# A change to a kernel

A Trainium2 kernel in raw Bass. Each change is traced through the code before it is run; then its result is given, and at the end why.

## The inputs

The reference program's inputs, by name, type and shape:

~~~text
x: float32 [3125, 256]
src: int32 [50000]
dst: int32 [50000]
edge_attr_2: float32 [50000, 2]
L0_gnn_W_forward: float32 [64, 256]
L0_gnn_W_reverse: float32 [64, 256]
L0_gnn_attn_forward: float32 [1, 4, 64]
L0_mix_Wq: float32 [4, 256, 256]
L0_mix_Wk: float32 [4, 256, 256]
L0_mix_Wv: float32 [4, 256, 256]
L0_mix_Wo: float32 [4, 256, 256]
L0_mix_bo: float32 [4, 256]
L0_mix_ln1_g: float32 [4, 256]
L0_mix_ln1_b: float32 [4, 256]
L0_mix_W1: float32 [4, 256, 1024]
L0_mix_b1: float32 [4, 1024]
L0_mix_W2: float32 [4, 1024, 256]
L0_mix_b2: float32 [4, 256]
L0_mix_ln2_g: float32 [4, 256]
L0_mix_ln2_b: float32 [4, 256]
L0_ffn_gate_w: float32 [256, 8]
L0_ffn_gate_b: float32 [8]
L0_ffn_W1: float32 [8, 256, 512]
L0_ffn_b1: float32 [8, 512]
L0_ffn_W2: float32 [8, 512, 256]
L0_ffn_b2: float32 [8, 256]
L1_gnn_weight: float32 [512, 256]
L1_gnn_bias: float32 [256]
L1_mix_w_qkv: float32 [256, 768]
L1_mix_b_qkv: float32 [768]
L1_mix_kln_g: float32 [32]
L1_mix_kln_b: float32 [32]
L1_mix_vln_g: float32 [32]
L1_mix_vln_b: float32 [32]
L1_mix_w1: float32 [256, 256]
L1_mix_b1: float32 [256]
L1_mix_w2: float32 [256, 256]
L1_mix_b2: float32 [256]
L1_ffn_Wr: float32 [256, 8]
L1_ffn_br: float32 [8]
L1_ffn_W1: float32 [8, 256, 256]
L1_ffn_b1: float32 [8, 256]
L1_ffn_g1: float32 [8, 256]
L1_ffn_be1: float32 [8, 256]
L1_ffn_m1: float32 [8, 256]
L1_ffn_v1: float32 [8, 256]
L1_ffn_W2: float32 [8, 256, 256]
L1_ffn_b2: float32 [8, 256]
L1_ffn_g2: float32 [8, 256]
L1_ffn_be2: float32 [8, 256]
L1_ffn_m2: float32 [8, 256]
L1_ffn_v2: float32 [8, 256]
L1_ffn_Wo: float32 [8, 256, 256]
L1_ffn_bo: float32 [8, 256]
~~~

## The kernel

This version passes the check below. Parts that the changes do not touch are left out, as marked.

~~~python
from contextlib import ExitStack, contextmanager
import concourse.bass as bass
from concourse import mybir
F32 = mybir.dt.float32
R32 = mybir.dt.float32r
I32 = mybir.dt.int32
ALU = mybir.AluOpType
ACT = mybir.ActivationFunctionType
AX = mybir.AxisListType
P = 128
D = 256
H = D // P
N = 3125
TP = 125
NT = N // TP
GT = 5
NG = NT // GT
TS = TP + 1
E = 50000
CH = 128
NCH = 400
RW = 100
RR = NCH // RW
CG = 10
NCG = NCH // CG
GC = CG // 2
PR = CG // 2
NPR = NCH // 2
W = 48
WS = 128
NW = 25
NP = NW * WS
MH = 4
# ... lines 34 to 39 left out
    def __call__(self, instruction, by=1):
# ... lines 41 to 62 left out
NL = 4
# ... lines 64 to 78 left out
UG = RR
UB = 2
# ... lines 81 to 87 left out
NUN = 32
UT = 2 * P
F_RET = F_MOE + NUN * MT
# ... lines 91 to 97 left out
NGR = (E + UG * CH - 1) // (UG * CH)
NGP = 60
NGA = NGR - NGP
W_KV = NGA - 2 * NG
NB_LOW = 2
LOW = NB_LOW * GT * TP
HALVES = (tuple(range(NB_LOW, NG)), tuple(range(NB_LOW)))
# ... lines 105 to 108 left out
NMA = 2 * NE * len(HALVES[0])
W_FIRST = [m for m, (e, g, u) in enumerate(UNIT_LIST) if g == UNIT_LIST[0 if m < NMA else NMA][1] and u == 0]
Y_TAB = Y_EXP + 2 * NUN
# ... lines 112 to 118 left out
def build(nc, ctx, a, out):
    def sem(name):
        return ctx.enter_context(nc.semaphore(name))
    def sb(name, shape, dt=F32, scope=ctx):
        return scope.enter_context(nc.sbuf_tensor(name, shape, dt))
# ... lines 124 to 126 left out
    table1 = dram("table1", (N, 2 * D))
    table2 = dram("table2", (N, D))
    yslots = dram("yslots", (NUN * UT, D))
    spill = dram("spill", (NCG, P, CG * MW))
# ... lines 131 to 136 left out
    srcT = sb("srcT", [P, NCH + 2 * CG], I32)
    relT = sb("relT", [P, NCH + UC])
    restT = sb("restT", [P, NCH])
    base_i = sb("base_i", [1, NPR], I32)
# ... lines 141 to 189 left out
    pg = ctx.enter_context(nc.psum_tensor("pg", [P, 1, 512], F32))
# ... lines 191 to 193 left out
    gat = sb("gat", [P, 2, GC, TW], F32, sg)
    m1 = sb("m1", [P, GC, MW], F32, sg)
    m2 = sb("m2", [P, 2, GC, MW], F32, sg)
# ... lines 197 to 311 left out
    b1u = sb("b1u", [P, NUN, MT], F32, s6m)
    tabi = sb("tabi", [P, 2 * NUN], I32, s6m)
    uei = sb("uei", [1, NUN], I32, s6m)
# ... lines 315 to 324 left out
    ue = sb("ue", [P, NUN], F32, s6m)
# ... lines 326 to 331 left out
    oha = sb("oha", [TP, 2, 2, GT, 2 * NUN], F32, s6m)
# ... lines 333 to 356 left out
    x_rows = sb("x_rows", [P, UB, UG, 2 * D], R32, s78)
    idx1 = sb("idx1", [P, UC], I32, s78)
    oh1 = sb("oh1", [P, UB, UG, TP], R32, s78)
# ... lines 360 to 364 left out
    rw = [sb(f"rw{k}", [P, H, D], R32, s7) for k in range(2)]
# ... lines 366 to 411 left out
    t_bank, a_bank, b_bank = pt[:, 0], pt[:, 1], pg[:, 0]
    def weights_of(m):
        e, g, u = UNIT_LIST[m]
        return e if m < NMA else NE + e
    def first_of(m):
        return 0 if m < NMA else NMA
    def last_of(m):
        return NMA - 1 if m < NMA else NM - 1
# ... lines 420 to 422 left out
        if m == first_of(m):
            F_A[m], F = F, F + 2
        if m < last_of(m):
            F_A[m + 1], F = F, F + 2
        F_B[m], F = F, F + 2
        Y_ADDS.append(Y_ADDS[-1] + SUB[UNIT_LIST[m][2]][1])
    R_A, R_B = {}, {}
    F = F_RET
    for m in range(2 * NG):
        if m == 0:
            R_A[m], F = F, F + 2
        if m + 1 < 2 * NG:
            R_A[m + 1], F = F, F + 2
        R_B[m], F = F, F + 2
    def y_head(h):
        return Y_AGG + h + (Y_ADDS[NMA] if h >= NTA else 0)
    def y_unit(m):
        return Y_AGG + (NTA if m < NMA else NT) + Y_ADDS[m]
    def d_done(m):
        return F_FFN1 + 4 + 4 * (m + 1)
    def first_tiles(m):
        return range(SUB[m % 2][1] - 1)
    def last_tile(m):
        return (SUB[m % 2][1] - 1,)
# ... lines 447 to 457 stand in the diff
    C_BIAS = [C_SOFT[0] + 1 + 3 * len(HALVES[0])]
    C_SOFT.append(C_BIAS[0] + len(HALVES[1]) + 1)
    C_BIAS.append(C_SOFT[1] + 1 + 3 * len(HALVES[1]))
    T_BIAS = [0, 1 + 3 * len(HALVES[0])]
    bias_items = [[(k, i) for k in range(len(half)) for i in range(3)] for half in HALVES]
    unit_banks = [[pa[:, i] for i in range(3)], [pt[:, i] for i in range(2)]]
    kv_banks = [pg[:, 0], pb[:, 1]]
    ret_banks = [pg[:, 0], pt[:, 0]]
    s_banks, v_bank = [pb[:, 0], pt[:, 0]], pt[:, 1]
    def win_bank(n):
        return (kv_banks if n < W_KV else ret_banks)[n % 2]
    s = {}
    for n in ("stage x_ld edge_ld w_ld const pool_w dve_w dve_go act_go pe_go "
              "mvr sdr hn_ready t_ps t_hi t_lo y_ps y_used row_st "
              "settle_DVE settle_PE settle_Pool settle_SP settle_Activation gat0 gat1 msg_ready msg_st0 msg_st1 "
              "msg_ld0 msg_ld1 msg_one oh_ready wm_ready ax_ready win_ps win_used "
              "g_ps g_used out_st "
              "up_ps gf_done f_hi f_lo act_used "
              "sm_ld bo_ld b2_ready wq_ld wvo_ld w1_ld w2_ld wq_hi wq_lo bq_go bq_ps bq_ev w1_hi w1_lo b1_ps b1_ready w1b w2_hi w2_lo "
              "n_st n_rs n_ap n_T n_hi n_lo h_st h_rs h_ap h_T h_hi h_lo q_sm q_T q_hi q_lo m_ps m_add "
              "kp_ps k_ev qp_ps q_ev kmax km_T km_red km_d km_go bc_ps k_sub k_corr k_exp q_sub q_exp "
              "t_acc cs_up tn_go tn_T ta_go cx_ps cx_go mo_ps mo_hi mo_lo d_ps d_add "
# ... lines 480 to 486 stand in the diff
    for new, old, value in (("e_ld0", "wq_ld", 128), ("e_ld1", "bo_ld", 128), ("e_ld2", "wvo_ld", 128), ("e_ld3", "sm_ld", 320),
                            ("row2_st0", "row_st", 32 * NG + 16), ("row2_st1", "x_ld", 32), ("x_ld1", "p7_ld", 0), ("x_ld2", "p9_ld", 0),
                            ("x_ld3", "f_ld0", 0), ("x_ld4", "f_ld1", 0), ("be6_ld", "w_ld", 48),
# ... lines 490 to 495 stand in the diff
    block = ctx.enter_context(nc.Block())
    xg = a["x"].rearrange("(g t p) d -> g p t d", g=NG, p=TP)
    og = out.rearrange("(g t p) d -> g p t d", g=NG, p=TP)
    def x_loaded(g):
        return s[f"x_ld{g}"] if g else s["x_ld"]
    def by_rows(dst, src_):
        for rows in (slice(0, 112), slice(112, TP)):
            yield dst[rows], src_[rows]
    def stage_end(eng, n):
        eng.drain().then_inc(s["stage"], 1)
        eng.wait_ge(s["stage"], 5 * n)
    def settle(eng):
        eng.sem_inc(s["settle_" + eng.engine.name], 1)
    def slot_free(t, j):
        return t + (2, 0, 1, 1, 1)[j]
    def hi_lo_products(ps, lhs, rhs, first=True, last=True):
        for n, (l, r) in enumerate(((0, 0), (0, 1), (1, 0))):
            mm = nc.tensor.matmul(ps, lhs(l), rhs(r), start=first and n == 0, stop=last and n == 2)
        return mm
    class Bank:
        def __init__(self, ap):
            self.ap, self.used = ap, None
        def take(self, engine):
# ... lines 519 to 521 left out
    def expert_of(values, u):
        return bass.ds(values[u], 1)
    def unit_experts(engine):
        return [v for i in range(0, NUN, 8) for v in nc.values_load_multi_w_load_instructions(
            uei[0:1, i:i + 8], engines=[engine], min_val=0, max_val=NE - 1,
            skip_runtime_bounds_check_because="stage 6 makes it with a minimum of NE - 1 from sums of comparisons")[1]]
# ... lines 528 to 535 left out
    y_banks = [[pa[:, 0], pa[:, 1]], [pa[:, 2], pg[:, 0]]]
# ... lines 537 to 558 left out
    def _(sp):
# ... lines 560 to 569 left out
        def edge_rows(to, flat, first, n, at=0, size=row, k=1):
            sp.dma_start(to[first:first + n, at * k:(at + size) * k],
                         flat[(first * row + at) * k:((first + n - 1) * row + at + size) * k].rearrange("(p e) -> p e", p=n)
                         ).then_inc(s["edge_ld"], 16)
        def pad_rows(to, flat, k=1):
# ... lines 575 to 607 left out
        for n, name in enumerate(("ln1", "ln2")):
# ... lines 609 to 627 left out
        def store_message(i):
            sp.wait_ge(s["msg_ready"], i + 1)
            sp.dma_start(spill[i // 2][:, i % 2 * GC * MW:(i % 2 + 1) * GC * MW],
# ... lines 631 to 637 left out
        for k, (l, g) in enumerate(slots):
# ... lines 639 to 651 left out
        for b in range(2):
            sp.wait_ge(s[f"msg_st{b}"], 16 * NCG)
# ... lines 654 to 656 left out
        for to, of in by_rows(xin[:, :, :], a["x"].rearrange("(t p) d -> p t d", p=TP)):
            sp.dma_start(to, of).then_inc(s["xin_ld"], 16)
        with sp.Fori(1, NCG // 2) as i:
            for b in range(2):
                sp.wait_ge(s["win_ps"], (i * 2 + b - 1) * PR)
                sp.dma_start(msg[:, b].rearrange("p c f -> p (c f)"),
                             spill[bass.ds(i * 2 + b, 1)].rearrange("o p c -> p (o c)")).then_inc(s[f"msg_ld{b}"], 16)
        with sp.If(rest_flag(sp) == 1):
            sp.wait_ge(s["win_ps"], NPR)
            with sp.Fori(0, NCG) as n:
                sp.wait_ge(s["ra_used"], n + 1)
                sp.dma_start(msg[:, 0].rearrange("p c f -> p (c f)"),
                             spill[bass.ds(n, 1)].rearrange("o p c -> p (o c)")).then_inc(s["ra_ld"], 16)
# ... lines 670 to 687 left out
        for n in range(2):
            for k, name in enumerate(("g", "be", "m", "v", "b")):
# ... lines 690 to 692 left out
        sp.wait_ge(s["tab_go"], past["tab_go"] + 1)
# ... lines 694 to 701 left out
        for u in range(NUN):
            for i in range(2):
                sp.wait_ge(s["yo_go"], past["yo_go"] + 2 * u + i + 1)
                sp.dma_start(yslots[(2 * u + i) * P:(2 * u + i + 1) * P, :], yo[:, i, :]).then_inc(s[f"yo_st{i}"], 16)
            if u + 3 < NUN:
                up_weights(u + 3)
            if u == 0:
# ... lines 709 to 713 left out
                for n, part in enumerate("gb"):
# ... lines 715 to 725 left out
        for t in range(NT):
            sp.wait_ge(s["y_used"], 3 + Y_TAB + t + 1)
            for to, of in by_rows(table1[t * TP:(t + 1) * TP], trow1[:, t % GT, :, :].rearrange("p k d -> p (k d)").bitcast(F32)):
# ... lines 729 to 731 left out
        def expert_loads(w):
            if w:
                sp.wait_ge(s["f_split"], w)
            for k, name in enumerate(("W1", "W2", "Wo")):
# ... lines 736 to 756 left out
    def _(pool):
# ... lines 758 to 785 left out
        def fetch(i):
            if i >= 2:
                pool.wait_ge(s["msg_ready"], i - 1)
            if i >= 1:
                pool.wait_ge(s[f"gat{(i - 1) % 2}"], 16 * GC * ((i - 1) // 2 + 1))
            for c in range(GC):
                pool.indirect_dma_start(out=gat[:, i % 2, c, :], out_offset=None, in_=table0,
                                        in_offset=bass.IndirectOffsetOnAxis(ap=srcT[:, i * GC + c:i * GC + c + 1], axis=0)
# ... lines 794 to 811 left out
        def fetch_next(i):
            if i + 2 < 2 * NCG:
# ... lines 814 to 850 left out
        def weigh_hots(n):
# ... lines 852 to 854 left out
            for at in (slice(0, 4), slice(4, CG)):
                cols = slice(n * CG + at.start, n * CG + at.stop)
                k = at.stop - at.start
                nc.gpsimd.tensor_tensor(ohx[:, n % 2, at, 0:MH - 1, :], ohx[:, n % 2, at, MH:MH + 1, :].to_broadcast([P, k, MH - 1, W]),
                                        ex[:, cols, 0:MH - 1].unsqueeze(3).to_broadcast([P, k, MH - 1, W]),
                                        ALU.mult).then_inc(s["wm_ready"], 1)
        for n in range(NCG):
# ... lines 862 to 881 left out
        for b in range(2):
            pool.wait_ge(s[f"row2_st{b}"], past[f"row2_st{b}"] + 32 * len(range(b, NG, 2)))
        pool.wait_ge(s["tab_go"], past["tab_go"] + 2)
        for u in range(NUN):
            if u >= 2:
                pool.wait_ge(s["xg_T"], past["xg_T"] + u - 1)
            for i in range(2):
                pool.indirect_dma_start(out=xtok[:, u % 2 * 2 + i, :], out_offset=None, in_=table2,
                                        in_offset=bass.IndirectOffsetOnAxis(ap=tabi[:, 2 * u + i:2 * u + i + 1], axis=0)
                                        ).then_inc(s[f"xg_ld{u % 2}"], 16)
            if u == 4:
                pool.wait_ge(s["bn_go"], 1)
                nc.gpsimd.tensor_tensor(bnp[:, :, 3, :], bnp[:, :, 3, :], bnh[:, :, :], ALU.pow).then_inc(s["bn_go"], 1)
        for i in range(2):
            pool.wait_ge(s[f"yo_st{i}"], past[f"yo_st{i}"] + 16 * NUN)
        for t in range(NT):
            if t >= 4:
                pool.wait_ge(s["cg_used"], past["cg_used"] + t - 3)
            for k in range(2):
                pool.indirect_dma_start(out=cg_rows(t, k), out_offset=None, in_=yslots,
                                        in_offset=bass.IndirectOffsetOnAxis(ap=si[:, k * NT + t:k * NT + t + 1], axis=0)
                                        ).then_inc(s[f"cg_ld{t % 4}"], 16)
        with pool.If(rest_flag(pool) == 1):
            for j in range(GT):
                pool.wait_ge(s[f"t1_st{j}"], 32 * NG)
            with pool.Fori(0, NU) as n:
                pool.wait_ge(s["rb_in"], n + 1)
                settle(pool)
                for c in range(UC):
                    pool.indirect_dma_start(out=x_rows[:, 0, c, :].bitcast(F32), out_offset=None, in_=table1,
                                            in_offset=bass.IndirectOffsetOnAxis(ap=idx1[:, c:c + 1], axis=0)
# ... lines 913 to 926 stand in the diff
            nc.gpsimd.tensor_tensor(ssr[:, t:t + 1], ss[:, t:t + 1], w_half[:, :], ALU.pow).then_inc(s["row_go"], 1)
        def row_root(h):
            t = TILES[h]
            pool.wait_ge(s["mvr"], Q_FFN1 + h + 1)
            me.link(pool, nc.gpsimd.tensor_tensor(w_rs[:, t:t + 1], w_ve[:, t:t + 1], w_half[:, :], ALU.pow))
            nc.gpsimd.tensor_tensor(w_nr[:, t:t + 1], w_nm[:, t:t + 1], w_rs[:, t:t + 1], ALU.mult).then_inc(s["sdr"], 1)
        def head_roots(first, end):
            for n in range(first, end + 2):
                if n - 2 >= first:
                    row_root(n - 2)
                if n < end:
                    out_root(n)
        for j in range(GT):
            pool.wait_ge(s[f"t1_st{j}"], 32 * NG)
        fetch_groups(range(NGA + UB))
        pool.wait_ge(s["act_used"], F_FFN1 + 4)
        for b in be5:
            me(nc.gpsimd.memset(b[:, :, :], 0.0))
        me(nc.gpsimd.memset(w_half[:, :], -0.5))
        me.join(pool)
        pool.nop().then_inc(s["const"], 1)
        head_roots(0, NTA)
        fetch_groups(range(NGA + UB, NGR))
# ... lines 950 to 952 left out
    def _(pe):
# ... lines 954 to 985 left out
        def turn_edges(r):
            pe.wait_ge(s["dve_go"], 3 + r)
            for k, rows in enumerate((srcf[:, r], relf[:, r], restf[:, r], attr_r[:, r, :, 0])):
# ... lines 989 to 992 left out
        def turn_bases():
            pe.wait_ge(s["dve_go"], 3 + RR)
            nc.tensor.matmul(pg[0:TP, 0, 0:RW], ones[0:RW, 0:TP], g_diag[:, :], start=True, stop=True)
            nc.tensor.transpose(pg[0:1, 0, P:P + RW], g_slot[:, :], ident[0:RW, 0:RW])
# ... lines 997 to 1024 left out
        def down(F, f, tiles, rhs, first, last, banks=unit_banks[0]):
# ... lines 1026 to 1088 left out
        def spread_max(l, g, ring):
            G = group(l, g)
            pe.wait_ge(s["km_go"], G + 1)
            nc.tensor.matmul(ring.take(pe)[0:TP, 0:D], ones[:, 0:TP], cm[:, :, :].rearrange("p h c -> p (h c)"),
                             start=True, stop=True).then_inc(s["bc_ps"], 1)
# ... lines 1094 to 1131 left out
        def keep_warm(count, bank=0):
# ... lines 1133 to 1284 left out
        for n in range(NCG):
            b = n % 2
            pe.wait_ge(s["msg_one"], n + 1)
            for q in range(PR):
                pe.wait_ge(s["wm_ready"], 2 * n + (1 if q < 2 else 2))
                pe.wait_ge(s["ax_ready"], n * PR + q + 1)
                if n:
                    pe.wait_ge(s["win_used"], (n - 1) * PR + q + 1)
# ... lines 1293 to 1295 left out
                last.then_inc(s["win_ps"], 1)
        with pe.If(rest_flag(pe) == 1):
            pe.wait_ge(s["win_used"], NPR)
            with pe.Fori(0, NCG * NW) as w:
                for c in range(CG):
# ... lines 1301 to 1303 left out
                    nc.tensor.matmul(pg[0:MF + 1, 0, 0:WS], msg[:, 0, c, 0:MF + 1], ohs[:, :],
# ... lines 1305 to 1314 left out
        def x_cols(g, u, k, r):
            first, n = SUB[u]
            return xT[r][:, bass.ds(g, 1) if not isinstance(g, int) else slice(g, g + 1), k,
# ... lines 1318 to 1326 left out
        def tile_logits(n):
            g, j = divmod(n, GT)
# ... lines 1329 to 1342 left out
        for g in range(NG):
            pe.wait_ge(s["dve_go"], 9 + RR + g)
            for k in range(2):
                for j in range(GT):
                    last = nc.tensor.matmul(pg[:, 0, 0:2 * NUN], hot_b(g)[0:TP, k, j, :], oha[:, g % 2, k, j, :],
                                            start=g == 0 and k == 0 and j == 0, stop=g == NG - 1 and k == 1 and j == GT - 1)
            last.then_inc(s["pe_go"], 1)
        def x_turn(u):
            pe.wait_ge(s[f"xg_ld{u % 2}"], past[f"xg_ld{u % 2}"] + 32 * (u // 2 + 1))
            if u >= 2:
                pe.wait_ge(s["xg_up"], past["xg_up"] + u - 1)
# ... lines 1354 to 1358 left out
        def expert_up(u, f):
            F = F_MOE + u * MT + f
            pe.wait_ge(s["xg_up"], past["xg_up"] + u + 1)
            pe.wait_ge(s[f"uw_ld{u % 3}"], past[f"uw_ld{u % 3}"] + 16 * (u // 3 + 1))
# ... lines 1363 to 1367 left out
        def expert_down(u, f):
            F = F_MOE + u * MT + f
            pe.wait_ge(s["gf_done"], F + 3)
            if f == 0 and u >= 2:
                pe.wait_ge(s["yo_go"], past["yo_go"] + 2 * (u - 1))
# ... lines 1373 to 1385 left out
        pe.wait_ge(s["tab_go"], past["tab_go"] + 1)
        experts = unit_experts(mybir.EngineType.PE)
        for b in range(4):
            pe.wait_ge(s[f"e_ld{b}"], past[f"e_ld{b}"] + 32)
        pe.wait_ge(s["tab_go"], past["tab_go"] + 2)
# ... lines 1391 to 1393 left out
        for n in range(NUN * MT):
            u, f = divmod(n, MT)
            if n + 1 < NUN * MT:
                expert_up(*divmod(n + 1, MT))
            if f == 2 and u + 2 < NUN:
# ... lines 1399 to 1407 left out
            pe.wait_ge(s["t_hi"], n + 1)
            pe.wait_ge(s["t_lo"], n + 1)
            for h in range(H):
                last = nc.tensor.transpose(pt[:, t % 2, h * P:h * P + TP], hn[:, t % GT, h * P:(h + 1) * P], ident[0:TP, 0:TP])
            last.then_inc(s["t_ps"], 1)
        def table_product(t):
            pe.wait_ge(s["t_lo"], T_L1 + t + 3)
            pe.wait_ge(s["y_used"], Y_TAB + t + 1)
            for h in range(H):
                last = hi_lo_products(pa[0:TP, t % 3, 0:D], lambda l: xT[l][:, t // GT, h, t % GT * TS:t % GT * TS + TP],
                                      lambda r: awx[r][:, h, :], h == 0, h == H - 1)
            last.then_inc(s["y_ps"], 1)
        for g in range(NG):
            for j in range(GT):
                turn_row(g * GT + j)
                if j:
                    table_product(g * GT + j - 1)
            table_product(g * GT + GT - 1)
        with pe.If(rest_flag(pe) == 1):
            with pe.Fori(0, NU * NT) as w:
                for c in range(UC):
                    pe.wait_ge(s["rb_oh"], w * UC + (c + 1))
                    for k in range(2):
# ... lines 1431 to 1448 stand in the diff
                last = hi_lo_products(pa[0:TP, (2 * t + k) % 3, 0:D], lambda l: xT[l][:, t // GT, h, t % GT * TS:t % GT * TS + TP],
                                      lambda r: kvw[r][:, h, k, :], h == 0, h == H - 1)
            last.then_inc(s["y_ps"], 1)
        def kv_sums(t):
            pe.wait_ge(s["kv_ready"], t + 1)
            j = t % GT
            at = {"start": t == 0, "stop": t == NT - 1}
            for h in range(H):
                nc.tensor.matmul(s_banks[h][:, 0:P + 1], kv[:, 4 * j + h, 0:P], kv[:, 4 * j + 2 + h, 0:P + 1], **at)
            nc.tensor.matmul(v_bank[:, 0:D].rearrange("p (h c) -> p h c", h=H), ones[0:TP, :], kv[:, 4 * j + 2:4 * j + 4, 0:P], **at
                             ).then_inc(s["g7"], 1)
        for _ in range(6):
            nc.tensor.matmul(pb[:, 1, 0:P], ones[:, :], ones[:, :], start=True, stop=True)
        pe.wait_ge(s["dve7"], 1)
        pe.wait_ge(s["t_lo"], T_L1 + NT + 2)
        for h in range(H):
            for k in range(H):
                last = nc.tensor.transpose(pt[:, h, k * P:(k + 1) * P], rwf[:, k, h * P:(h + 1) * P], ident[:, :])
        last.then_inc(s["pe7"], 1)
        for n in range(NT + 4):
            if n < NT:
                for k in range(2):
                    kv_product(n, k)
# ... lines 1472 to 1489 left out
        pe.wait_ge(s["win_used"], groups_added(W_KV))
        def ret_a(m):
            g, u = divmod(m, 2)
            for f in range(2):
                up(R_A[m] + f, f, SUB[u][1] * TS, lambda l, k: rw[l][:, k, f * P:(f + 1) * P], lambda r, k: x_cols(g, u, k, r))
# ... lines 1495 to 1499 left out
        def ret_d(m):
            g, u = divmod(m, 2)
# ... lines 1502 to 1536 left out
        def gate_product(h):
            t = TILES[h]
            g, j = divmod(t, GT)
# ... lines 1540 to 1542 left out
            for k in range(H):
                last = hi_lo_products(pg[0:TP, 0, j * NE:(j + 1) * NE], lambda l: xT[l][:, g, k, j * TS:j * TS + TP],
# ... lines 1545 to 1568 left out
        def unit_d(m, tiles):
# ... lines 1570 to 1573 left out
                pe.wait_ge(s["y_used"], 3 + y_unit(m))
            else:
                pe.wait_ge(s["y_used"], 3 + y_unit(m - 1))
            if m < first_of(m) + 2:
                pe.wait_ge(s["cw_go"], C_BIAS[m >= NMA])
            for i in tiles:
                for k in range(H):
                    mm = hi_lo_products(unit_banks[u][i][0:TP, 0:D], lambda l: actb[l][:, 2 * u + k, i * TS:i * TS + TP],
                                        lambda r: fw[w % 2][r][:, 2 * H + k, :], k == 0, k == H - 1)
                if i < SUB[u][1] - 1:
                    mm.then_inc(s["y_ps"], 1)
                else:
                    mm.then_inc(s["act_used"], 4)
        def bias_sums(b):
            pe.wait_ge(s["cw_go"], C_SOFT[b])
            pe.wait_ge(s["p9_ld"], 32 + 16 * 17)
            for k, g in enumerate(HALVES[b]):
                last = nc.tensor.transpose(pt[0:GT * NE, 0, k * P:k * P + TP], lg[:, g * GT:(g + 1) * GT, :].rearrange("p t e -> p (t e)"),
                                           ident[0:TP, 0:TP])
            last.then_inc(s["cwt"], 1)
            pe.wait_ge(s["cw_go"], C_SOFT[b] + 1)
            for q, (k, i) in enumerate(bias_items[b]):
                n = min(2, GT - 2 * i)
                if q >= 3:
                    pe.wait_ge(s["cw_go"], C_SOFT[b] + q - 1)
# ... lines 1599 to 1610 stand in the diff
            unit_a(first)
            bias_sums(b)
            for m in range(first, end):
                if m + 1 < end:
                    unit_a(m + 1)
                if m > first:
                    unit_d(m - 1, first_tiles(m - 1))
                window_burst(m)
                unit_b(m)
                if m > first:
                    unit_d(m - 1, last_tile(m - 1))
            unit_d(end - 1, first_tiles(end - 1))
            unit_d(end - 1, last_tile(end - 1))
        stage_end(pe, 5)
    @block.scalar
    def _(act):
        def root(q):
            act.wait_ge(s["mvr"], q + 1)
            nc.scalar.activation(sd[:, :], ve[:, :], ACT.Sqrt).then_inc(s["sdr"], 1)
        def upper(t, j, y, F=None, kept=None):
            act.wait_ge(s["t_ps"], t + 1 + GT)
            if y is not None:
                act.wait_ge(s["y_ps"], y)
            if F is not None:
                act.wait_ge(s["gf_done"], F + 2)
            if kept is not None:
                act.wait_ge(s["xT_ready"], kept + 1)
            nc.scalar.activation(hT[0][:, :, j, 0:TP],
                                 pt[:, j % 2, 0:H * P].rearrange("p (h c) -> p h c", h=H)[:, :, 0:TP],
                                 ACT.Copy).then_inc(s["t_hi"], 1)
        act.nop().then_inc(s["t_hi"], 2)
        act.nop().then_inc(s["gf_done"], 2)
        act.nop().then_inc(s["f_hi"], 2)
        def row_keep(t):
            act.wait_ge(s["y_ps"], t + 1)
# ... lines 1646 to 1701 left out
        def k_evict(l, g, p, bank=a_bank):
# ... lines 1703 to 1828 left out
        for n in range(NCG):
# ... lines 1830 to 1854 left out
        act.wait_ge(s["tab_go"], past["tab_go"] + 2)
        for u in range(NUN):
# ... lines 1857 to 1861 left out
        act.nop().then_inc(s["f_hi"], NUN * MT)
        act.wait_ge(s["yo_go"], past["yo_go"] + 2 * NUN)
        act.wait_ge(s["y_ps"], Y_EXP + 2 * NUN)
        for i in range(2):
            act.wait_ge(s[f"yo_st{i}"], past[f"yo_st{i}"] + 16 * NUN)
# ... lines 1867 to 1881 left out
        for g in range(NG):
            t = g * GT
            act.wait_ge(s["row_go"], g + 1)
# ... lines 1885 to 1914 left out
        def unit_hidden(F, f, to, n, func, bias, scale=1.0, free=None):
# ... lines 1916 to 1920 left out
            if free is not None:
# ... lines 1922 to 1936 left out
        def split_upper(w, part):
# ... lines 1938 to 1941 left out
            at = slice(part * 3, part * 3 + 3)
            nc.scalar.activation(fw[w % 2][0][:, at, :], fraw[:, at, :], ACT.Copy).then_inc(s["e_ready"], 1)
# ... lines 1944 to 1990 left out
        for b, (first, end) in enumerate(((0, NMA), (NMA, NM))):
# ... lines 1992 to 2006 left out
    def _(dve):
# ... lines 2008 to 2113 left out
        def edge_columns(r):
            dve.wait_ge(s["pe_go"], 3 + r)
            cols = slice(r, NCH, RR)
            me(nc.vector.tensor_copy(srcT[:, cols], pb[:, 0, 0:RW]))
# ... lines 2118 to 2122 left out
            nc.vector.tensor_copy(base_i[:, r // 2:NPR:RR // 2], pb[0:1, 1, P:P + RW]).then_inc(s["dve_go"], 1)
        def edge_sides():
            dve.wait_ge(s["pe_go"], 3 + RR)
            me(nc.vector.tensor_scalar(side[:, 0, :], pg[0:TP, 0, 0:RW], rowf[0:TP, 0:1], None, ALU.is_gt))
            me(nc.vector.tensor_copy(slot_i[:, :], pg[0:1, 0, P:P + RW]))
# ... lines 2128 to 2161 left out
        def zt(t, n=1):
            part = z[:, t:t + n, :] if isinstance(t, int) else z[:, bass.ds(t, n), :]
            return part.rearrange("p o d -> p (o d)") if n == 1 else part
        def tile_of(x, t, lo, hi):
            part = x[:, t:t + 1, lo:hi] if isinstance(t, int) else x[:, bass.ds(t, 1), lo:hi]
# ... lines 2167 to 2171 left out
        def add_y(y, k, out_ap, in_ap, F=None):
            if F is None:
# ... lines 2174 to 2178 left out
        def split(out_, in_, scale=None):
            if scale is None:
# ... lines 2181 to 2185 left out
        me(nc.vector.memset(srcT[:, NCH:NCH + 2 * CG], 0))
# ... lines 2187 to 2235 left out
        def q_evict(l, g, p, bank=b_bank):
# ... lines 2237 to 2247 left out
        def ffn_add(l, g, t):
# ... lines 2249 to 2253 left out
            at = z[:, g * GT + t, :]
            nc.vector.tensor_tensor(at, at, d_banks[(G * GT + t) % 3][0:TP, 0:D], ALU.add).then_inc(s["d_add"], 1)
# ... lines 2256 to 2282 left out
        def k_subtract(l, g, bank=a_bank):
            G = group(l, g)
            dve.wait_ge(s["bc_ps"], G + 1)
# ... lines 2286 to 2357 left out
        def message(i):
            b = i % 2
            dve.wait_ge(s[f"gat{b}"], (i // 2 + 1) * 16 * GC)
            if i >= 2:
                dve.wait_ge(s[f"msg_st{b}"], i // 2 * 16)
            weight = [dirT[:, k, i * GC:(i + 1) * GC].unsqueeze(2).to_broadcast([P, GC, MW]) for k in range(2)]
# ... lines 2364 to 2368 left out
            me(nc.vector.scalar_tensor_tensor(score[:, i * GC:(i + 1) * GC, :], m2[:, b, :, MF:MW], 0.2, m2[:, b, :, MF:MW], ALU.mult, ALU.max))
        def score_max(k):
            first, last = (msg_first[group(k, 0)] if k else 0), (msg_first[group(k + 1, 0)] if k + 1 < NL else 2 * NCG)
            me.join(dve)
            me(nc.vector.tensor_reduce(hpart[:, k, :], score[:, first * GC:last * GC, :].rearrange("p c h -> p h c"), AX.X, ALU.max))
# ... lines 2374 to 2563 left out
        def add_windows(n, starts):
            for q, at in enumerate(starts):
                dve.wait_ge(s["win_ps"], n * PR + q + 1)
                if n * PR + q:
                    dve.wait_ge(s["win_used"], n * PR + q)
                nc.vector.tensor_tensor(acc[:, :, bass.ds(at, W)], acc[:, :, bass.ds(at, W)],
                                        wbank[q][0:MF + 1, 0:(MH + 1) * W].rearrange("p (k n) -> p k n", k=MH + 1),
                                        ALU.add).then_inc(s["win_used"], 1)
        one_hots(0)
        for n in range(NCG):
            if n + 1 < NCG:
# ... lines 2575 to 2580 left out
        dve.wait_ge(s["win_used"], NPR)
        dve.wait_ge(s["act_go"], 2 + MH)
        dve.nop().then_inc(s["win_used"], PR)
        def rest_one_hots(k, column, nodes, one_hot, free, ready):
            dve.wait_ge(free, k + 1)
            settle(dve)
            nc.vector.tensor_tensor(one_hot[:, 0:TP], nodes[:, 0:TP], restT[:, bass.ds(column, 1)].to_broadcast([P, TP]),
                                    ALU.is_equal).then_inc(ready, 1)
        with dve.If(rest_flag(dve) == 1):
            mr = Tally(s["ra_w"])
            dve.nop().then_inc(s["ra_mm"], 1)
            with loop(dve, NCG, (mr, 2 + (CG + 3) * NW)) as n:
# ... lines 2593 to 2600 left out
                with loop(dve, NW, (mr, CG + 3)) as w:
                    for c in range(CG):
                        dve.wait_ge(s["ra_mm"], (n * NW + w) * CG + (c + 1))
                        settle(dve)
                        mr.link(dve, nc.vector.tensor_tensor(ohs[:, :], iow[:, :], restT[:, bass.ds(n * CG + c, 1)].to_broadcast([P, WS]),
                                                             ALU.is_equal))
                        nc.vector.tensor_tensor(ohr, ohs[:, :].unsqueeze(1).to_broadcast([P, MH, WS]),
                                                ex[:, bass.ds(n * CG + c, 1), :].rearrange("p o h -> p (o h)").unsqueeze(2).to_broadcast([P, MH, WS]),
# ... lines 2609 to 2611 left out
                    at = acc[:, 0:MH, bass.ds(w * WS, WS)]
                    mr(nc.vector.tensor_tensor(at, at, pb[0:MF + 1, 0, 0:MH * WS].rearrange("p (k n) -> p k n", k=MH), ALU.add))
                    at = acc[:, MH:MH + 1, bass.ds(w * WS, WS)].rearrange("p o n -> p (o n)")
                    mr(nc.vector.tensor_tensor(at, at, pg[0:MF + 1, 0, 0:WS], ALU.add))
# ... lines 2616 to 2620 left out
        def sums(t):
# ... lines 2622 to 2631 left out
        inverted = invert(0, sums(0))
        for t in range(NT):
            if t + 1 < NT:
                summed = sums(t + 1)
# ... lines 2636 to 2654 left out
        def add_weighted(y, bank, j, t, done=None):
            if done is None:
# ... lines 2657 to 2673 left out
        def gate_apply(g):
# ... lines 2675 to 2677 left out
            if g >= 2:
                dve.wait_ge(s[f"row2_st{g % 2}"], past[f"row2_st{g % 2}"] + 32 * (g // 2))
# ... lines 2680 to 2743 left out
        for b in range(2):
            dve.wait_ge(s[f"row2_st{b}"], past[f"row2_st{b}"] + 32 * len(range(b, NG, 2)))
        slot_of = [s12[:, 1 + n, :].rearrange("p (k t) -> p k t", k=2) for n in range(2)]
        by_unit = [P, NUN, NE]
        hits = fs[:, :, :, :].rearrange("p k t e -> p (k t e)")[:, 0:NUN * NE].rearrange("p (u e) -> p u e", e=NE)
        own = scan[:, 0].rearrange("p t e -> p (t e)")[:, 0:NUN * NE].rearrange("p (u e) -> p u e", e=NE)
        def experts_of_units():
            me.link(dve, nc.vector.tensor_tensor(hits, iota[:, 0:NUN].unsqueeze(2).to_broadcast(by_unit),
# ... lines 2752 to 2755 left out
        for g in range(NG):
# ... lines 2757 to 2761 left out
            hot_a = [TP, 2, GT, 2 * NUN]
# ... lines 2763 to 2765 left out
            me.link(dve, nc.vector.tensor_tensor(oha[:, g % 2], iota[0:TP, 0:2 * NUN].unsqueeze(1).unsqueeze(1).to_broadcast(hot_a),
# ... lines 2767 to 2771 left out
        dve.wait_ge(s["be6_ld"], past["be6_ld"] + 32)
# ... lines 2773 to 2776 left out
        dve.wait_ge(s["tab_go"], past["tab_go"] + 1)
        nc.vector.tensor_copy(tabi[:, :], pg[:, 0, 0:2 * NUN]).then_inc(s["tab_go"], 1)
        experts = unit_experts(mybir.EngineType.DVE)
        def x_keep(u):
            dve.wait_ge(s["xg_T"], past["xg_T"] + u + 1)
# ... lines 2782 to 2784 left out
        def keep_y(u):
            for i in range(2):
# ... lines 2787 to 2791 left out
                if u:
                    dve.wait_ge(s[f"yo_st{i}"], past[f"yo_st{i}"] + 16 * u)
# ... lines 2794 to 2819 left out
        for u in range(NUN):
            if u:
                keep_y(u - 1)
            if u + 2 < NUN:
# ... lines 2824 to 2833 left out
        keep_y(NUN - 1)
        dve.nop().then_inc(s["f_lo"], NUN * MT)
        dve.nop().then_inc(s["y_used"], 2 * NUN)
# ... lines 2837 to 2839 left out
        def lower_rows(t):
            dve.wait_ge(s["t_hi"], T_L1 + t + 3)
            at = slice(t % GT * TS, t % GT * TS + TP)
            nc.vector.tensor_tensor(xT[1][:, t // GT, :, at], pt[:, t % 2, 0:H * P].rearrange("p (h c) -> p h c", h=H)[:, :, 0:TP],
                                    xT[0][:, t // GT, :, at], ALU.subtract).then_inc(s["t_lo"], 1)
        def table_lower(t):
            dve.wait_ge(s["tr_hi"], past["tr_hi"] + t + 1)
            nc.vector.tensor_tensor(trow1[:, t % GT, 1, :], pa[0:TP, t % 3, 0:D], trow1[:, t % GT, 0, :], ALU.subtract).then_inc(s["y_used"], 1)
        def row_scales(g):
# ... lines 2849 to 2851 left out
            nc.vector.scalar_tensor_tensor(r7[:, 1, tiles], mv[:, :, 0], -1.0, r7[:, 0, tiles], ALU.mult, ALU.mult).then_inc(s["row_go"], 1)
            me(nc.vector.tensor_scalar(r7[:, 2, tiles], r7[:, 0, tiles], 1.0, None, ALU.add))
        dve.wait_ge(s["hn_ready"], T_L1 + 1)
        for g in range(NG):
            before = (g - 1) * GT
            for j in range(GT):
                t = g * GT + j
                dve.wait_ge(s[f"cg_ld{t % 4}"], past[f"cg_ld{t % 4}"] + 32 * (t // 4 + 1))
# ... lines 2860 to 2869 left out
                dve.wait_ge(s["cg_used"], past["cg_used"] + t + 1)
                me(nc.vector.bn_stats(st6[:, j, :], zt(t)))
            me.join(dve)
            for j in range(GT):
                me(nc.vector.bn_aggr(mv[:, j, :], st6[:, j, :]))
            me.join(dve)
            nc.vector.tensor_scalar(ve[:, :], mv[:, :, 1], EPS, None, ALU.add).then_inc(s["mvr"], 1)
            if g:
                lower_rows(before + GT - 1)
                table_lower(before + GT - 2)
        row_scales(NG - 1)
        table_lower(NT - GT - 1)
        def one_hots1(n):
            if n < NGR:
                at = edge_group(n) * UG
                nc.vector.tensor_tensor(oh1[:, n % UB], iota[:, 0:TP].unsqueeze(1).to_broadcast([P, UG, TP]),
                                        posT[:, at:at + UG].unsqueeze(2).to_broadcast([P, UG, TP]), ALU.is_equal).then_inc(s["o1_ready"], 1)
        starts = {}
        def window_start(n):
            first, end = (0, NGA) if n < NGA else (NGA, NGR)
            if (n - first) % 10 == 0:
                k = min(10, end - n)
                regs = nc.values_load_multi_w_load_instructions(
                    slot_i[0:1, edge_group(n):edge_group(n) + k], engines=[mybir.EngineType.DVE], min_val=0, max_val=NT - 1,
                    skip_runtime_bounds_check_because="stage 1 makes it from a count of NT - 1 comparisons")[1]
# ... lines 2895 to 2903 stand in the diff
                nc.vector.scalar_tensor_tensor(to, sums, side[:, 1 - k, g:g + 1], to, ALU.mult, ALU.add).then_inc(s["win_used"], 1)
# ... lines 2905 to 2914 stand in the diff
                table_lower(t - 1)
        for n in range(UB):
            one_hots1(n)
        table_lower(NT - 1)
        dve.wait_ge(s["p7_ld"], 32 + 16 * 27)
        me(nc.vector.tensor_tensor(bsum[:, :], bs2[:, 0, :], bs2[:, 1, :], ALU.add))
        me(nc.vector.memset(kv[:, :, P:P + 1], 1.0))
        me.join(dve)
        dve.nop().then_inc(s["dve7"], 1)
        dve.wait_ge(s["acc1_0"], past["acc1_0"] + 1)
        with dve.If(rest_flag(dve) == 1):
            mr = Tally(s["rb_w"])
            dve.nop().then_inc(s["rb_mm"], 1)
            with loop(dve, NU, (mr, 1 + 2 * NT)) as n:
                dve.wait_ge(s["rb_mm"], n * (NT * UC) + 1)
                settle(dve)
                nc.vector.tensor_copy(idx1[:, :], srcT[:, bass.ds(n * UC, UC)]).then_inc(s["rb_in"], 1)
                mr(nc.vector.tensor_copy(iow1[:, :], iota[:, :]))
                mr.join(dve)
                dve.wait_ge(s["rb_ld"], n * (16 * UC) + 16 * UC)
                settle(dve)
                with loop(dve, NT, (mr, 2)) as w:
                    for c in range(UC):
# ... lines 2938 to 2940 left out
                    at_ = acc1[:, bass.ds(w, 1), :].rearrange("p o d -> p (o d)")
# ... lines 2942 to 3022 left out
        for h in range(H):
            at = slice(h * P, (h + 1) * P)
            rest = slice((1 - h) * P, (2 - h) * P)
            me(nc.vector.tensor_tensor(rwf[:, h, at], pa[:, h, at], ident[:, :], ALU.add))
            me(nc.vector.tensor_copy(rwf[:, h, rest], pa[:, h, rest]))
        me.join(dve)
        split([w[:, :, :] for w in rw], rwf[:, :, :])
# ... lines 3030 to 3040 left out
        def ret_add(m):
            g, u = divmod(m, 2)
# ... lines 3043 to 3058 left out
        def split_lower(w, part):
            dve.wait_ge(s["e_ready"], 2 * w + part + 1)
            at = slice(part * 3, part * 3 + 3)
            low = nc.vector.tensor_tensor(fw[w % 2][1][:, at, :], fraw[:, at, :], fw[w % 2][0][:, at, :], ALU.subtract)
# ... lines 3063 to 3074 left out
        def out_rows(h):
            t = TILES[h]
            dve.wait_ge(s["row_go"], NG + h + 1)
# ... lines 3078 to 3082 left out
        def out_lower(h):
            t = TILES[h]
            dve.wait_ge(s["t_hi"], T_FFN1 + h + 3)
            at = slice(t % GT * TS, t % GT * TS + TP)
            nc.vector.tensor_tensor(xT[1][:, t // GT, :, at], pt[:, h % 2, 0:H * P].rearrange("p (h c) -> p h c", h=H)[:, :, 0:TP],
                                    xT[0][:, t // GT, :, at], ALU.subtract).then_inc(s["t_lo"], 1)
        def logits(k):
            g = TILES[k * GT] // GT
            dve.wait_ge(s["lg_go"], (k + 1) * GT)
            nc.vector.tensor_tensor(lg[:, g * GT:(g + 1) * GT, :], pg[0:TP, 0, 0:GT * NE].rearrange("p (t e) -> p t e", e=NE),
# ... lines 3093 to 3113 left out
            e, g, u = UNIT_LIST[m]
            t0 = g * GT + SUB[u][0]
            for i in tiles:
                add_weighted(y_unit(m) + i, unit_banks[u][i], e, t0 + i, d_done(m) if i == SUB[u][1] - 1 else None)
        def bias_adds(b):
            dve.wait_ge(s["cwt"], T_BIAS[b] + 1)
            n = len(HALVES[b])
            nc.vector.tensor_copy(cwT[:, 0:n, :], pt[0:GT * NE, 0, 0:n * P].rearrange("p (k c) -> p k c", c=P)[:, :, 0:TP]).then_inc(s["cw_go"], 1)
            lower_a(NMA * b)
            for q, (k, i) in enumerate(bias_items[b]):
                n = min(2, GT - 2 * i)
                t = HALVES[b][k] * GT + 2 * i
                dve.wait_ge(s["cwt"], T_BIAS[b] + 2 + q)
                nc.vector.tensor_tensor(z[:, t:t + n, :], z[:, t:t + n, :], pa[0:TP, q % 3, 0:n * D].rearrange("p (t d) -> p t d", d=D),
                                        ALU.add).then_inc(s["cw_go"], 1)
            dve.wait_ge(s["cw_go"], C_BIAS[b])
        for b, (first, end) in enumerate(((0, NMA), (NMA, NM))):
            head(NTA if b else 0, NT if b else NTA)
            gate_softmax(2 + 2 * b, slice(HALVES[b][0] * GT, (HALVES[b][-1] + 1) * GT))
            bias_adds(b)
            for m in range(first, end):
                if m + 1 < end:
                    lower_a(m + 1)
                if m > first:
                    dve.wait_ge(s["y_used"], 3 + y_unit(m - 1))
                    add_unit(m - 1, first_tiles(m - 1))
                add_burst(burst(m))
                lower_b(m)
                if m > first:
                    add_unit(m - 1, last_tile(m - 1))
                w = weights_of(m)
                part = m - W_FIRST[w]
                if part in (0, 1) and w + 1 < 2 * NE:
                    split_lower(w + 1, part)
            add_unit(end - 1, first_tiles(end - 1))
            add_unit(end - 1, last_tile(end - 1))
        stage_end(dve, 5)
def kernel(**inputs):
    import numpy as _np
    import concourse.bacc as _bacc
    from concourse import mybir as _mybir
    from concourse.bass_utils import run_bass_kernel_spmd as _run
    nc = _bacc.Bacc("TRN2", target_bir_lowering=False, num_devices=1, dynamic_dma_scratch_size=4096)
    arrays, args = {}, {}
    for name, value in inputs.items():
        v = _np.ascontiguousarray(value)
        arrays[f"in_{name}_dram"] = v
        args[name] = nc.dram_tensor(f"in_{name}_dram", v.shape, _mybir.dt.from_np(v.dtype), kind="ExternalInput").ap()
    out = nc.dram_tensor("out_0_dram", (N, D), _mybir.dt.float32, kind="ExternalOutput").ap()
    gps_kernel(nc, args, out)
    r = _run(nc, [arrays], core_ids=[0])
    return r.results[0]["out_0_dram"]
~~~

## The check

Each version is built for the chip and then run in the instruction-level simulator with its race detector on. The run must end, and the outputs must be finite and agree with the reference within bounds. A version can fail by a data race, a semaphore race, a deadlock, NaN or inf, wrong values, a read of memory that it has not written, or a refusal by the build. The simulator fills memory that was never written with NaN and refuses most reads of bytes that still belong to an earlier tile.

## Change 1, to the kernel above

~~~diff
--- before.py
+++ after.py
@@ -447,11 +447,16 @@
     def edge_group(n):
         return NGP + n if n < NGA else n - NGA
     def burst(m):
-        k = NGA + m // 4 * 5 + m % 4
-        return range(k, k + (2 if m % 4 == 3 else 1)) if m < NMA else range(0)
-    def rows_landed(n):
-        b = n % UB
-        return s[f"rw{b}"], 16 * UG * (n // UB + 1) + len(range(b, NT, 4)) * 32
+        k = NGA * UG + 5 * m
+        return range(k, k + 5) if m < NMA else range(0)
+    def burst_sums(n):
+        return pg[0:TP, 0, n % 2 * D:(n % 2 + 1) * D]
+    def chunk_landed(k):
+        b = k % (UB * UG)
+        return s[f"rw{b}"], (32 * len(range(b, NT, 4)) if b < 4 else past.get(f"rw{b}", 0)) + 16 * (k // (UB * UG) + 1)
+    def chunk_used(k):
+        n, c = divmod(k, UG)
+        return (s["win_ps"], NPR + n + 1) if c == UG - 1 else (s["ch_used"], past["ch_used"] + n * (UG - 1) + c + 1)
     def groups_added(n):
         return NPR + PR + 2 * n
     C_SOFT = [len(HALVES[0]) + 1]
@@ -480,7 +485,7 @@
               "xin_ld p6_ld lg_go ex_go cw_go e_ready "
               "t1_st0 t1_st1 t1_st2 t1_st3 t1_st4 z_ready p7_ld kv_go sq_go kv_ready pe7 dve7 g7 "
               "ra_ld ra_used ra_oh ra_mm ra_w rb_ld rb_in rb_oh rb_mm rb_w rb_sum "
-              "cwt cwg_in row_go rw0 rw1 rw2 rw3 rw4 o1_ready "
+              "cwt cwg_in row_go rw0 rw1 rw2 rw3 rw4 rw7 o1_ready "
               "p9_ld f_ld0 f_ld1 f_split bn_go act9").split():
         s[n] = sem(n)
     past = {}
@@ -490,6 +495,7 @@
                             ("tab_go", "tn_go", NL), ("acc1_0", "ta_go", NL), ("xg_ld0", "gat0", 16 * GC * NCG), ("xg_ld1", "gat1", 16 * GC * NCG),
                             ("xg_T", "n_T", 3 * NG * NL), ("xg_up", "n_hi", 3 * NG * NL),
                             ("yo_go", "m_add", 3 * NG * NL), ("uw_ld0", "msg_st0", 16 * NCG), ("uw_ld1", "msg_st1", 16 * NCG), ("uw_ld2", "msg_ld0", 8 * NCG), ("yo_st0", "w1_ld", 48), ("yo_st1", "w2_ld", 64),
+                            ("rw5", "gat0", 16 * GC * NCG + 16 * NUN), ("rw6", "gat1", 16 * GC * NCG + 16 * NUN), ("ch_used", "bc_ps", NL * NG),
                             ("cg_ld0", "rw0", 0), ("cg_ld1", "rw1", 0), ("cg_ld2", "rw2", 0), ("cg_ld3", "rw3", 0),
                             ("cg_used", "d_add", GT * NL * NG), ("tr_hi", "q_hi", 3 * NG * NL)):
         s[new], past[new] = s[old], value
@@ -913,14 +919,14 @@
                                             ).then_inc(s["rb_ld"], 16)
             pool.wait_ge(s["rb_sum"], 1)
         def fetch_groups(groups):
-            for n in groups:
-                if n >= UB:
-                    pool.wait_ge(s["win_ps"], NPR + n - UB + 1)
-                for c in range(UG):
-                    at = edge_group(n) * UG + c
-                    pool.indirect_dma_start(out=x_rows[:, n % UB, c, :].bitcast(F32), out_offset=None, in_=table1,
-                                            in_offset=bass.IndirectOffsetOnAxis(ap=srcT[:, at:at + 1], axis=0)
-                                            ).then_inc(s[f"rw{n % UB}"], 16)
+            for k in range(groups.start * UG, groups.stop * UG):
+                if k >= UB * UG:
+                    pool.wait_ge(*chunk_used(k - UB * UG))
+                n, c = divmod(k, UG)
+                at = edge_group(n) * UG + c
+                pool.indirect_dma_start(out=x_rows[:, n % UB, c, :].bitcast(F32), out_offset=None, in_=table1,
+                                        in_offset=bass.IndirectOffsetOnAxis(ap=srcT[:, at:at + 1], axis=0)
+                                        ).then_inc(s[f"rw{k % (UB * UG)}"], 16)
         def out_root(h):
             t = TILES[h]
             pool.wait_ge(s["sq_go"], 2 * NT + h + 1)
@@ -1431,18 +1437,20 @@
                         last = nc.tensor.matmul(pb[0:TP, 0, 0:D], ohs1[:, 0:TP], x_rows[:, 0, c, k * D:(k + 1) * D],
                                                 start=c == 0 and k == 0, stop=c == UC - 1 and k == 1)
                     last.then_inc(s["rb_mm"], 1)
-        def group_sums(n, to):
-            pe.wait_ge(*rows_landed(n))
-            pe.wait_ge(s["o1_ready"], n + 1)
-            for c in range(UG):
-                for k in range(2):
-                    last = nc.tensor.matmul(to, oh1[:, n % UB, c, :], x_rows[:, n % UB, c, k * D:(k + 1) * D],
-                                            start=c == 0 and k == 0, stop=c == UG - 1 and k == 1)
-            last.then_inc(s["win_ps"], 1)
+        def chunk_sums(q, to):
+            n, c = divmod(q, UG)
+            if c == 0:
+                pe.wait_ge(s["o1_ready"], n + 1)
+            pe.wait_ge(*chunk_landed(q))
+            for k in range(2):
+                last = nc.tensor.matmul(to, oh1[:, n % UB, c, :], x_rows[:, n % UB, c, k * D:(k + 1) * D],
+                                        start=c == 0 and k == 0, stop=c == UG - 1 and k == 1)
+            last.then_inc(s["win_ps" if c == UG - 1 else "ch_used"], 1)
         def windows(n):
             if n >= 2:
                 pe.wait_ge(s["win_used"], groups_added(n - 1))
-            group_sums(n, win_bank(n)[0:TP, 0:D])
+            for q in range(n * UG, (n + 1) * UG):
+                chunk_sums(q, win_bank(n)[0:TP, 0:D])
         def kv_product(t, k):
             pe.wait_ge(s["y_used"], Y_L1 + 2 * t + k + 1)
             for h in range(H):
@@ -1599,12 +1607,10 @@
                 nc.tensor.matmul(pa[0:TP, q % 3, 0:n * D], cwT[:, k, :], be5[i][:, :, :].rearrange("p t d -> p (t d)"),
                                  start=True, stop=True).then_inc(s["cwt"], 1)
         def window_burst(m):
-            groups = burst(m)
-            if not groups:
-                return
-            pe.wait_ge(s["win_used"], groups_added(groups[0]))
-            for q, n in enumerate(groups):
-                group_sums(n, pg[0:TP, 0, q * D:(q + 1) * D])
+            for q in burst(m):
+                if q % UG == 0:
+                    pe.wait_ge(s["win_used"], groups_added(q // UG - 1))
+                chunk_sums(q, burst_sums(q // UG))
         for b, (first, end) in enumerate(((0, NMA), (NMA, NM))):
             pe.wait_ge(s["win_used"], groups_added(NGR if b else NGA))
             head(NTA if b else 0, NT if b else NTA)
@@ -2895,9 +2901,9 @@
                 for i in range(k):
                     starts[n + i] = regs[i]
             return starts[n]
-        def add_group(n, sums, last=None):
+        def add_group(n, sums):
             at, g = window_start(n), edge_group(n)
-            dve.wait_ge(s["win_ps"], NPR + (n if last is None else last) + 1)
+            dve.wait_ge(s["win_ps"], NPR + n + 1)
             dve.wait_ge(s["win_used"], groups_added(n))
             for k in range(2):
                 to = acc1[:, k:k + NT, :][:, bass.ds(at, 1), :].rearrange("p o d -> p (o d)")
@@ -2905,10 +2911,11 @@
         def add_windows1(n):
             add_group(n, win_bank(n)[0:TP, 0:D])
             one_hots1(n + UB)
-        def add_burst(groups):
-            for q, n in enumerate(groups):
-                add_group(n, pg[0:TP, 0, q * D:(q + 1) * D], groups[-1])
-                one_hots1(n + UB)
+        def add_burst(chunks):
+            for q in chunks:
+                if q % UG == UG - 1:
+                    add_group(q // UG, burst_sums(q // UG))
+                    one_hots1(q // UG + UB)
         for t in range(NT - GT, NT):
             lower_rows(t)
             if t > NT - GT:
~~~

### Trace

1. Hunks in order.
 - `burst(m)` now returns chunk numbers. `rows_landed` goes. `burst_sums`, `chunk_landed` and `chunk_used` come in.
 - One new semaphore, `rw7`.
 - Aliases: `rw5` on `gat0`, `rw6` on `gat1`, `ch_used` on `bc_ps`.
 - Pool `fetch_groups`: waits and increments per chunk into `x_rows[:, n % UB, c, :]`.
 - PE `group_sums` becomes `chunk_sums`, and `windows` loops over four chunks.
 - PE `window_burst`: five chunks, sums in halves of `pg` bank 0, a new `win_used` wait.
 - DVE `add_group` loses `last`.
 - DVE `add_burst` adds a group at its fourth chunk.

2. Ranges. NGR = (50000+511)//512 = 98, NGA = 38, NPR = 200, PR = 5, UG = 4, UB = 2. The old bursts cover 5 groups per 4 units. For 60 groups NMA is 48, so NE is 8 (NMA = 2*NE*3). New chunks: m=0 gives 152..156, m=1 gives 157..161, m=47 gives 387..391. The total is 98*4 = 392, so coverage is exact. The `srcT` column for the highest edge group is 97*4+3 = 391, inside 400.

3. Do the landing counts hold? `cg_ld{t % 4}` adds 32 per tile on rw0..rw3. The lengths are 7, 6, 6, 6, so the bases are 224, 192, 192, 192, as in `32 * len(range(b, NT, 4))`.
 - rw5: `gat0` gets 16*5 per even message, 40 of them, which is 3200. Then `xg_ld0` adds 32 for each of 16 even units, which is 512. The sum 3712 equals `16 * GC * NCG + 16 * NUN`. rw6 is the same for odd numbers.
 - rw4 and rw7 start at 0. No printed line increments `rw4`; omitted lines could.
 The counts close.

4. Can two DMAs in flight share one of these semaphores? The Trainium skill's DMA page warns that partial increments of two DMAs can add up. Chunk k+8 is issued only after `pool.wait_ge(*chunk_used(k - UB * UG))` in its own numbering, so after PE consumed chunk k, and PE had waited for `chunk_landed(k)`. One DMA is outstanding per slot. The earlier users of `gat0/1` are finished: PE waited for each `xg_ld` before `xg_T`, and Pool later waits for all `yo_st`. Closed.

5. Does `chunk_used` count correctly? `bc_ps` rises once per (l, g), NL*NG = 20, and `past` is 20. For group n, chunks 0..2 add to `ch_used`, so chunk (n, c) ends at 20+3n+c+1, and chunk 3 raises `win_ps` to 200+n+1. For k=8 the wait is `ch_used` 21; for k=11 it is `win_ps` 201; for k=391 the wait is for chunk 383 = (95, 3), `win_ps` 296. These match. Both counters are raised only by PE here, in order. Slot k%8 equals (n%2)*4+c, so the memory matches the semaphore.

6. Can Pool block? The first call, `range(NGA + UB)`, fetches chunks 0..159 and needs at most chunk 151, which is in `windows`. The second needs chunks 152..383, consumed in bursts m=0..46. `head_roots(0, NTA)` stands before that second call, as before. Chunk 383 is reached at m=46, before the second half's head. No cycle.

7. One-hots. PE waits for `o1_ready` n+1 at c=0. DVE makes hot n after adding group n-2. Chunk (n-2, 3) is q-5 relative to q=(n, 0), so from group 40 on it lies in an earlier burst, and `add_burst` of that burst makes the hot; for groups 38 and 39 `add_windows1` does. DVE had waited for `win_ps` of n-2 before overwriting `oh1[:, n % 2]`. Closed.

8. Does an accumulation group survive from one burst to the next? Group 39 starts at chunk 156 in burst 0 and continues at 157..159 in burst 1. In between, PE runs `unit_b(0)`, `unit_a(2)` and `unit_d`. `unit_banks` are `pa` and `pt`. The bank used by `up` is left out. The old code left sums in `pg` for DVE at the same place, but that does not establish the bank of `up`, so this stays unproved. Groups are sequential: group 39's `start` clears the bits of the whole bank, but group 38 has no more matmuls by then. Its data stays, as the PSUM page states. Byte contents are sound.

9. Does PE write `pg` while DVE reads it? The halves are `pg[0:TP, 0, n % 2 * D:(n % 2 + 1) * D]`: 2 x 256 fp32 = 2048 bytes, both halves of one 2 KiB bank. Take m=0.
 - q=152: PE waits `groups_added(37)` = 205+74 = 279. The half-loop's opening wait already asked for `groups_added(NGA)` = 281. Group 38 goes to columns 0..255.
 - q=155: its last matmul sets `win_ps` to 239.
 - q=156, n=39: PE waits `groups_added(38)` = 281, already true. It then waits for the landing of chunk 156 and for `o1_ready` 40, and starts matmuls into columns 256..511.
 - DVE: `dve.wait_ge(s["win_ps"], NPR + n + 1)` is 239, then the two `scalar_tensor_tensor` with `sums` = columns 0..255. They raise `win_used` to 282 and 283.

 Nothing makes PE's chunk 156 wait for 283, and nothing makes DVE's read wait for chunk 156.

10. Is that difference of columns enough? The Trainium skill's PSUM page says two engines in the same bank and quadrant collide even at disjoint columns, raising `PSUM_COLLISION`, with colliding reads returning wrong data. Both accesses cover partitions 0..124, all four quadrants. The old code prevented this on both sides: `pe.wait_ge(s["win_used"], groups_added(groups[0]))` waited until every earlier group was added, and `add_group(..., groups[-1])` made DVE wait until the last group of the burst was written. Both are gone.

11. Is there an indirect ordering? `o1_ready` n+1 comes after adding n-2 only. `chunk_landed(156)` depends on Pool having seen chunk 148 used. Neither involves the add of group 38. In burst 1, chunks 157..159 carry no `win_used` wait. Chunk 160 (n=40) waits `groups_added(39)` = 283, which orders the overwritten half's bytes but not the read of group 39 at the other half. The exposure therefore repeats at every group boundary. By contrast `windows(n)` uses `groups_added(n - 1)` with two different banks, where that count suffices.

12. Remaining places. `window_start` indices are unchanged. At m=47 chunk 391 closes group 97, so the later `groups_added(NGR)` is met. The list holds 155 names with `rw7`, against 256 hardware semaphores; how many are reserved is not printed. The operands keep the old shapes and dtypes.

13. Weighing. Counts, slots and liveness close. The unordered PE write and DVE read of the same `pg` bank at chunk 156 against the add of group 38 does not. No semaphore orders the pair on any schedule. Byte ranges are disjoint, so only a check by bank catches it. Lesser doubts are the unseen bank of `up` and the semaphore total. The forecast is a race reported as a PSUM bank conflict.

Verdict before the run: it fails with a data race (chance of passing: 22 in 100).

### Result

The version failed with a data race.

~~~text
PsumBankConflict: PSUM bank conflict (core 0): DVE READ(pg) and the earlier PE WRITE(pg) both use PSUM bank 7, partitions 0-31, and nothing orders them: the earlier instruction is PE instruction #10609 and engine DVE is only synchronized with PE instructions through #10607.
Prior Instruction I-20543 :  PE Matmult out=[dt.float32@pg_set+256:[[512, 125], [1, 256]]] in=[dt.float32r@x_rows_set+2304:[[4096, 128], [1, 256]], dt.float32r@oh1_set+500:[[1000, 128], [1, 125]]] start_tensor_calc=False stop_tensor_calc=False tile_size=(128, 128) tile_position=(0, 0)  update:S[bc_ps]++1
Current Instruction I-42424 : DVE TensorScalarPtr out=[dt.float32@acc1_set:R[DVE_tmp_42422][[6656, 125], [1, 256]]] in=[dt.float32@pg_set:[[512, 125], [1, 256]], dt.float32@side_set+100:[[200, 125], [1, 1]], dt.float32@acc1_set:R[DVE_tmp_42422][[6656, 125], [1, 256]]] op0=AluOpType.mult reverse0=False op1=AluOpType.add reverse1=False apply_transpose=False is_tensor_scalar_addr=False is_scalar_tensor_tensor=True is_tensor_tensor_scan=False negate_second_output=False  update:S[win_used]++1
~~~

## Trying a fix

Steps 9 to 11 found this. PE #10609 writes `pg` at +256, group n's half, while DVE reads the other half, group n-1; both use bank 7. `groups_added(q // UG - 1)` omits n-1. PE must wait for that add before chunk (n, 0), which also orders later chunks.

~~~diff
--- before.py
+++ after.py
@@ -1610,5 +1610,5 @@
             for q in burst(m):
                 if q % UG == 0:
-                    pe.wait_ge(s["win_used"], groups_added(q // UG - 1))
+                    pe.wait_ge(s["win_used"], groups_added(q // UG))
                 chunk_sums(q, burst_sums(q // UG))
         for b, (first, end) in enumerate(((0, NMA), (NMA, NM))):
~~~

Before group 39, PE now waits for 205 + 78 = 283, so both DVE reads of group 38 are over; before group 97 it waits for 399. DVE's read of group n follows its `win_ps`, and PE stays out until it ends. DVE needs only PE work issued before this wait, so no cycle appears. Left-out users of `rw4`, `bc_ps` or the `gat` counters could still hide a second fault, a moderate risk. Chance of passing: 87 in 100.

The patched version passed the check.

The pass confirms that the simulator finds no unordered pair in `pg` once PE waits for `groups_added(q // UG)`; the patched version was not run on a chip. This cures the fault. Five chunks per unit, the per-chunk fetches and the two halves stay. It gives up the overlap of PE's chunks of a group with DVE's add of the previous one, an overlap that the single bank does not allow. No other place to mend shows in the printed lines.

## Why change 1 failed

The deciding rule is in the message and on the Trainium skill's PSUM page: two engines in one bank and quadrant must be ordered, disjoint columns included. Before the change, PE waited on `groups_added(groups[0])` and DVE waited for `groups[-1]`. That page measured wrong reads on trn2, so a chip is harmed when the two overlap (this kernel on a chip: not run).

The trace in hindsight. Step 9 decided it, with step 10 supplying the bank rule.

Step 3 is false in "No printed line increments `rw4`": the new `.then_inc(s[f"rw{k % (UB * UG)}"], 16)` raises it for k % 8 = 4.

Step 11 goes beyond the printed lines in "repeats at every group boundary". Chunks 171 and 172 fall in bursts 3 and 4 with `unit_b(3)` between, and its waits are left out. Inside one burst, as at 155/156, 159/160, 163/164 and 167/168, the exposure holds.

Step 8's open bank of `up` rests on left-out lines. The patched version's pass makes a checked conflict there unlikely, as its groups also stay open across units.

To carry over. When a change lets one engine start the next PSUM accumulation while another engine still reads the previous one, compare banks and quadrants, not columns, and check that the wait count covers the most recent read.
